# A change to a kernel

A Trainium2 kernel in Tile. Each change is traced through the code before it is run; then its result is given, and at the end why.

## The inputs

From the reference program:

~~~python
kernel_name = 'mk_gnn_ffn_d4_gnn_r32_202eb6'
~~~

The reference program's inputs, by name, type and shape:

~~~text
x: float32 [3125, 256]
src: int32 [50000]
dst: int32 [50000]
L0_gnn_W: float32 [256, 256]
L0_gnn_att_src: float32 [4, 64]
L0_gnn_att_dst: float32 [4, 64]
L0_gnn_bias: float32 [256]
L0_ffn_router_w: float32 [8, 256]
L0_ffn_w1: float32 [8, 256, 256]
L0_ffn_b1: float32 [8, 256]
L0_ffn_w2: float32 [8, 256, 256]
L0_ffn_b2: float32 [8, 256]
L1_gnn_W1: float32 [256, 256]
L1_gnn_a1_src: float32 [4, 64]
L1_gnn_a1_dst: float32 [4, 64]
L1_gnn_W2: float32 [256, 256]
L1_gnn_a2_src: float32 [1, 256]
L1_gnn_a2_dst: float32 [1, 256]
L1_ffn_U_i: float32 [256, 256]
L1_ffn_V_i: float32 [256, 256]
L1_ffn_b_i: float32 [256]
L1_ffn_U_f: float32 [256, 256]
L1_ffn_V_f: float32 [256, 256]
L1_ffn_b_f: float32 [256]
L1_ffn_U_c: float32 [256, 256]
L1_ffn_V_c: float32 [256, 256]
L1_ffn_b_c: float32 [256]
L1_ffn_U_o: float32 [256, 256]
L1_ffn_V_o: float32 [256, 256]
L1_ffn_b_o: float32 [256]
L2_gnn_W1: float32 [256, 256]
L2_gnn_b1: float32 [256]
L2_gnn_W2: float32 [256, 256]
L2_gnn_b2: float32 [256]
L2_gnn_W3: float32 [256, 256]
L2_gnn_b3: float32 [256]
L2_ffn_Wr: float32 [256, 8]
L2_ffn_br: float32 [8]
L2_ffn_ln_g: float32 [8, 256]
L2_ffn_ln_b: float32 [8, 256]
L2_ffn_W1: float32 [8, 256, 1024]
L2_ffn_b1: float32 [8, 1024]
L2_ffn_W2: float32 [8, 1024, 256]
L2_ffn_b2: float32 [8, 256]
L3_gnn_W: float32 [256, 256]
L3_ffn_Wg: float32 [256, 8]
L3_ffn_bg: float32 [8]
L3_ffn_W1: float32 [8, 256, 512]
L3_ffn_b1: float32 [8, 512]
L3_ffn_W2: float32 [8, 512, 256]
L3_ffn_b2: float32 [8, 256]
~~~

## The kernel

This version passes the check below. Parts that the changes do not touch are left out, as marked.

~~~python
from contextlib import ExitStack
import concourse.bass as bass
import concourse.tile as tile
from concourse import mybir
from concourse.ap import dram_disjoint_views
from concourse._compat import with_exitstack
from concourse.masks import make_identity
F32 = mybir.dt.float32
I32 = mybir.dt.int32
BF16 = mybir.dt.bfloat16
FP16 = mybir.dt.float16
AF = mybir.ActivationFunctionType
ALU = mybir.AluOpType
AX = mybir.AxisListType
PSUM = bass.MemoryType.PSUM
DRAM = bass.MemoryType.DRAM
P = 128
N = 3125
NT = 25
NP = NT * P
LAST = N - (NT - 1) * P
D = 256
KD = D // P
NH, HC = 4, 64
E = 8
EP, ET = 125, 400
DUMP = NP * NP
GRP = 5
WIN, HALF = 16, 100
CAP, RUN, PICK = 384, 32, 25
# ... lines 31 to 39 stand in the diff
FOUR = 4
SLOTS = (2 * N + E * (P - 1)) // P
PE_ONLY, SP_ONLY = (mybir.EngineType.PE,), (mybir.EngineType.SP,)
GROUPS, CHUNK = 2, 49
ROUNDS = 5
PARTS = 3
SKIP = 20
TOL = 2.0**-16
EPS = 1e-5
NEG = -1.0e30
TINY = 1e-25
def spans(width):
    return [(t, min(width, NT - t)) for t in range(0, NT, width)]
def even_spans(width, tiles=NT):
    count = -(-tiles // width)
    cuts = [-(-tiles * i // count) for i in range(count + 1)]
    return [(a, b - a) for a, b in zip(cuts, cuts[1:])]
class Net:
    def __init__(self, ctx, tc, w, out):
        self.tc, self.nc, self.w, self.out = tc, tc.nc, w, out
        nc = tc.nc
        const = ctx.enter_context(tc.tile_pool(name="const", bufs=1))
        dram = ctx.enter_context(tc.tile_pool(name="dram", bufs=1, space=DRAM))
        self.x = const.tile([P, NT, D], F32, name="x")
        self.ident = const.tile([P, P], F32, name="ident")
        make_identity(nc, self.ident)
        self.ones = const.tile([P, P], F32, name="ones")
        nc.vector.memset(self.ones, 1.0)
        self.expo = const.tile([P, NT], F32, name="expo")
        nc.vector.memset(self.expo, -0.5)
        self.flags = const.tile([1, 7], F32, name="flags")
        nc.vector.memset(self.flags, 0.0)
        self.deg = const.tile([P, NT], F32, name="deg")
        self.real = const.tile([P, NT], F32, name="real")
        nc.vector.memset(self.real, 1.0)
        nc.vector.tensor_reduce(self.real[:, NT - 1 :], self.ident[:, 0:LAST], AX.X, ALU.add)
        self.slots = dram.tile([E * EACH, D + 1], F32, name="slots")
        self.results = dram.tile([2 * NP + SLOTS * P, D], F32, name="results")
        self.after = const.tile([P, P], F32, name="after")
        nc.gpsimd.affine_select(
            out=self.after, in_=self.ones, compare_op=ALU.is_gt, fill=0.0, base=0,
            pattern=[[1, P]], channel_multiplier=-1,
        )
        self.from_ = const.tile([P, GROUPED, MANY], I32, name="from")
        self.within = const.tile([P, GROUPED, MANY], BF16, name="within")
        self.places = const.tile([P, GROUP], F32, name="places")
        nc.gpsimd.iota(
# ... lines 87 to 92 stand in the diff
        ]
        self.ct = dram.tile([DUMP + P, 1], F32, name="ct")
        self.ct16 = dram.tile([DUMP, 1], BF16, name="ct16")
        self.ident16 = const.tile([P, P], BF16, name="ident16")
        nc.vector.tensor_copy(self.ident16, self.ident)
        self.slot_views = dram_disjoint_views(self.slots, 8)
        self.result_views = dram_disjoint_views(self.results, 4)
        self.use_table(self.ct16)
    def use_table(self, of):
        self.ctm = of[0:DUMP, :].rearrange("(t p d) o -> p t (d o)", p=P, d=NP)
    def pool(self, ctx, name, bufs, **kw):
        if "space" not in kw:
            kw["reuse_waits"] = "tile"
        return ctx.enter_context(self.tc.tile_pool(name=name, bufs=bufs, **kw))
    def load(self, pool, name, shape, rearrange=None, **kw):
        t = pool.tile(shape, F32, name=name)
# ... lines 109 to 111 left out
    def load_matrix(self, pool, name, cols):
        return self.load(pool, name, [P, KD, cols], "(k p) o -> p k o", p=P)
    def load_row(self, pool, name, cols):
        t = pool.tile([P, cols], F32, name=name)
        self.nc.sync.dma_start(t, self.w[name].to_broadcast([P, cols]))
# ... lines 117 to 121 left out
        for t0 in range(0, NT - 1, 6):
# ... lines 123 to 164 left out
    def inverse_root(self, pool, to, var):
        nc, shape = self.nc, list(to.shape)
# ... lines 167 to 178 left out
        pt = psum.tile([P, KD, P], F32, name="tp", padded_shape=[P, 512 // P, P])
# ... lines 180 to 183 left out
    def in_line(self, turn, use, ahead=2):
# ... lines 185 to 193 left out
    def edges_by_window(self, ctx, c, keep):
        nc = self.nc
        psum = self.pool(ctx, "tabps", 2, space=PSUM)
        dram = self.pool(ctx, "tabdram", 1, space=DRAM)
        edges = self.w["edges"]
# ... lines 199 to 202 left out
        runs = dram.tile([RUNS, 2 * P], I32, name="runs")
# ... lines 204 to 206 left out
        def number(name, pattern, rows=P, to=None, channel=0):
            shape = [rows] + [size for step, size in pattern]
            t = c.tile(shape, F32, name=name)
            nc.gpsimd.iota(
                t, pattern=pattern, base=0, channel_multiplier=channel,
                allow_small_or_imprecise_dtypes=True,
# ... lines 213 to 215 left out
            short = to.tile(shape, FP16, name=name + "s")
# ... lines 217 to 219 left out
        base = number("base", [[WIN * HALF, 2]], HALF, channel=WIN)
# ... lines 221 to 229 left out
        three = [EP, 2 * HALF, ET // PICK]
# ... lines 231 to 235 left out
        some = c.tile([EP, 2 * HALF], F32, name="some")
        nc.vector.tensor_reduce(some, below, AX.X, ALU.add)
        row = c.tile([HALF, 3], I32, name="row")
# ... lines 239 to 246 left out
        two = GROUP // WIN
# ... lines 248 to 251 left out
        for m, cut in ((HALF, slice(0, 2)), (GROUPED, slice(2, 3))):
# ... lines 253 to 259 left out
        rows = c.tile([HALF, 3, MANY], I32, name="rows")
        for j in range(MANY):
# ... lines 262 to 264 left out
        return runs, rows, (base, base32), psum
    def edges_by_column(self, c, keep, after, runs, rows, bases, psum):
        nc = self.nc
        raw = c.tile([HALF, 2, CAP, 2], I32, name="raw")
        raw32 = c.tile([GROUPED, MANY * P, 2], I32, name="rawgroup")
        with self.tc.issue_after(self.last_pow):
            for i in range(2):
                for j in range(TILES):
                    nc.gpsimd.indirect_dma_start(
                        out=raw[:, i, j * P : (j + 1) * P].rearrange("p e c -> p (e c)"),
                        out_offset=None, in_=runs,
                        in_offset=bass.IndirectOffsetOnAxis(ap=rows[:, i, j : j + 1], axis=0),
                    )
            for j in range(MANY):
                nc.gpsimd.indirect_dma_start(
                    out=raw32[:, j * P : (j + 1) * P].rearrange("p e c -> p (e c)"),
                    out_offset=None, in_=runs,
                    in_offset=bass.IndirectOffsetOnAxis(
                        ap=rows[:GROUPED, 2, j : j + 1], axis=0
# ... lines 284 to 288 left out
    def numbers_by_group(self, c, keep, raw, base, psum):
        nc = self.nc
        sides = [GROUPED, MANY * P]
        source = c.tile(sides, F32, name="source")
        nc.vector.tensor_copy(source, raw[:, :, 0])
        nc.vector.tensor_scalar(source, source, 0.0, None, op0=ALU.max)
        rel = c.tile(sides, F32, name="relgroup")
        nc.vector.tensor_copy(rel, raw[:, :, 1])
        nc.vector.tensor_scalar(rel, rel, base, None, op0=ALU.subtract)
        inside = c.tile(sides, F32, name="insidegroup")
        nc.vector.tensor_scalar(inside, rel, 0.0, None, op0=ALU.is_ge)
        nc.vector.scalar_tensor_tensor(
            inside, rel, float(GROUP), inside, op0=ALU.is_lt, op1=ALU.mult
        )
        self.found = keep.tile([GROUPED, 1], F32, name="found")
# ... lines 304 to 309 stand in the diff
                nc.tensor.transpose(
                    pt[:, j * GROUPED : (j + 1) * GROUPED], of[:, j * P : (j + 1) * P],
                    self.ident[:GROUPED, :GROUPED],
                )
            nc.vector.tensor_copy(
                to, pt[:, : MANY * GROUPED].rearrange("p (j w) -> p w j", w=GROUPED)
            )
    def numbers_by_column(self, c, keep, raw, base, psum):
        nc = self.nc
        sides = [HALF, 2, CAP]
        part = c.tile(sides, I32, name="part")
        low = c.tile(sides, F32, name="low")
        nc.vector.tensor_scalar(part, raw[:, :, :, 0], P - 1, None, op0=ALU.bitwise_and)
        nc.vector.tensor_copy(low, part)
        high = c.tile(sides, F32, name="high")
        nc.vector.tensor_scalar(part, raw[:, :, :, 0], 7, None, op0=ALU.logical_shift_right)
        nc.vector.tensor_copy(high, part)
        rel = c.tile(sides, F32, name="rel")
        nc.vector.tensor_copy(rel, raw[:, :, :, 1])
        for i in range(2):
            nc.vector.tensor_scalar(
                rel[:, i], rel[:, i], base[:, i : i + 1], None, op0=ALU.subtract
            )
        inside = c.tile(sides, F32, name="inside")
        nc.vector.tensor_scalar(inside, rel, 0.0, None, op0=ALU.is_ge)
        nc.vector.scalar_tensor_tensor(
            inside, rel, float(WIN), inside, op0=ALU.is_lt, op1=ALU.mult
        )
        key = c.tile(sides, F32, name="key")
        nc.vector.scalar_tensor_tensor(key, high, float(WIN), rel, op0=ALU.mult, op1=ALU.add)
        for t in (key, rel):
            nc.vector.scalar_tensor_tensor(t, t, 1.0, inside, op0=ALU.add, op1=ALU.mult)
            nc.vector.tensor_scalar(t, t, -1.0, None, op0=ALU.add)
        turned = []
        for name, of in (("relt", rel), ("lowt", low), ("keyt", key)):
            to = keep.tile([P, 2 * HALF, TILES], FP16, name=name)
            for i in range(2):
                pt = psum.tile([P, 512], F32, name="tabp")
                for j in range(TILES):
                    nc.tensor.transpose(
                        pt[:, j * HALF : (j + 1) * HALF], of[:, i, j * P : (j + 1) * P],
                        self.ident[:HALF, :HALF],
                    )
                nc.scalar.copy(
# ... lines 354 to 356 left out
            turned.append(to)
        self.relt, self.lowt, self.keyt = turned
    def count_degrees(self, ctx, c):
        nc = self.nc
        relt = self.relt
        one = self.pool(ctx, "tabdeg", 1, space=PSUM)
# ... lines 363 to 367 left out
        quarter = HALF // 10
        four = [P, quarter, 2 * WIN, 2 * TILES]
        pairs = relt.rearrange("p (q two) j -> p q (two j)", two=2)
        def some(q0):
            hot = c.tile(four, BF16, name=f"same{q0 // quarter % 2}")
            nc.vector.tensor_tensor(
                hot, pairs[:, q0 : q0 + quarter].unsqueeze(2).to_broadcast(four),
                self.rows32.unsqueeze(1).to_broadcast(four), op=ALU.is_equal,
            )
            for q in range(q0, q0 + quarter):
                t, r = divmod(q, 4)
                for j in range(2 * TILES):
                    nc.tensor.matmul(
                        pd[r * 32 : (r + 1) * 32, t : t + 1], hot[:, q - q0, :, j], self.ones16,
                        start=(j == 0), stop=(j == 2 * TILES - 1), tile_position=(0, r * 32),
                    )
        def sums():
# ... lines 385 to 403 left out
            left = self.flags[:, 5:6]
# ... lines 405 to 411 left out
        for t0, n in spans(4):
            pr = psum.tile([P, 512], F32, name="tp")
# ... lines 414 to 432 left out
                cols = out.tile([P, NT, block * WIN], BF16, name="cols")
# ... lines 434 to 484 left out
            before = c.tile([P, P], F32, name="before")
# ... lines 486 to 524 left out
                    rel = wk.tile([EP, block], F32, name="rel")
# ... lines 526 to 536 left out
    def degrees(self, ctx, c, wk, di):
        nc = self.nc
        psum = self.pool(ctx, "degpsum", 1, space=PSUM)
        iota = c.tile([P, P], F32, name="iota")
# ... lines 541 to 545 left out
        parts = []
        for name, op, value in (
            ("tile", ALU.logical_shift_right, 7), ("row", ALU.bitwise_and, P - 1)
        ):
            nc.vector.tensor_scalar(half, di, value, None, op0=op)
            part = c.tile([EP, ET], F32, name=name)
# ... lines 552 to 555 left out
        for t0 in range(0, ET, eight):
            hot = []
            for part, size in zip(parts, (NT, P)):
                three = [EP, eight, size]
# ... lines 560 to 571 left out
    def table_columns(self, pool, t0, n, width, loops, few=GRP):
        nc = self.nc
        groups = []
        for s in range(0, NT, few):
# ... lines 576 to 580 left out
            for t in range(t0, t0 + n):
                if loops and s <= t < s + m:
                    own = c[:, t - s, (t - t0) * P : (t - t0 + 1) * P]
# ... lines 584 to 590 left out
    def parted(self, pool, to, src, t0, n):
        nc = self.nc
        for j in range(0, n, 2):
            m = min(2, n - j)
            high, mid, low = [to[:, t0 + j : t0 + j + m, i, :] for i in range(PARTS)]
            left = pool.tile([P, 2, D], F32, name="left")[:, :m, :]
# ... lines 597 to 601 left out
    def parts(hs, s):
# ... lines 603 to 605 left out
    def attention_weights(self, pool, name, att, nh):
        nc, width = self.nc, D // nh
        all_ = pool.tile([P, KD, nh * (width + 2)], F32, name=name + "x")
        wt = all_.rearrange("p k (h c) -> p k h c", h=nh)
        for k in range(KD):
            nc.sync.dma_start(
                wt[:, k, :, :width],
                self.w[name][k * P : (k + 1) * P, :].rearrange("p (h c) -> p h c", h=nh),
            )
        for i, a in enumerate(att):
            row = self.load_row(pool, a, D).rearrange("p (h c) -> p h c", h=nh)
            prod = pool.tile([P, KD, nh, width], F32, name=a + "prod")
            nc.vector.tensor_mul(
                prod, wt[:, :, :, :width], row.unsqueeze(1).to_broadcast([P, KD, nh, width])
            )
            nc.vector.tensor_reduce(wt[:, :, :, width + i], prod, AX.X, ALU.add)
        return all_
    def values(self, psum, xt, wt, hv, t):
        ph = psum.tile([P, 512], F32, name="tp")
        cols = wt.shape[-1]
        self.product(ph[:, :cols], xt, wt)
        self.nc.scalar.copy(hv[:, t].rearrange("p h c -> p (h c)"), ph[:, :cols])
    def prepare(self, pool, psum, name, nh, hv, rows):
        nc, width = self.nc, D // nh
        three = [P, NT, nh]
        sources, targets = hv[:, :, :, width], hv[:, :, :, width + 1]
        most = pool.tile([P, nh], F32, name=name + "most")
        nc.vector.tensor_reduce(most, sources.rearrange("p t h -> p h t"), AX.X, ALU.max)
        pt = psum.tile([P, 512], F32, name="tp")
        nc.tensor.transpose(pt[:nh, :P], most, self.ident)
        top = pool.tile([nh, 1], F32, name=name + "top")
        nc.vector.tensor_reduce(top, pt[:nh, :P], AX.X, ALU.max)
        diag = pool.tile([nh, nh], F32, name=name + "diag")
        nc.vector.tensor_scalar(diag, self.ident[:nh, :nh], top, None, op0=ALU.mult)
        pm = psum.tile([P, 512], F32, name="tp")
        nc.tensor.matmul(pm[:, :nh], self.ones[:nh, :], diag, start=True, stop=True)
        nc.vector.tensor_copy(most, pm[:, :nh])
        m = most.unsqueeze(1).to_broadcast(three)
        u = pool.tile(three, F32, name=name + "u")
        nc.vector.tensor_sub(u, m, sources)
        nc.vector.tensor_scalar(u, u, 0.0, None, op0=ALU.max)
        target = pool.tile(three, F32, name=name + "target")
        nc.vector.tensor_add(target, m, targets)
        small, source = sources, targets
        nc.scalar.activation(small, u, AF.Exp, scale=-0.2)
        nc.scalar.activation(source, u, AF.Exp, scale=-0.8)
        nc.scalar.activation(target, target, AF.Exp, scale=-0.8)
        nc.vector.tensor_scalar(target, target, 1.0, None, op0=ALU.min)
        for t0, n in spans(5):
            vals = hv[:, t0 : t0 + n, :, :width]
            nc.vector.tensor_mul(
                vals, vals,
                small[:, t0 : t0 + n, :].unsqueeze(3).to_broadcast([P, n, nh, width]),
            )
            self.put_rows(rows, hv.rearrange("p t h c -> p t (h c)")[:, t0 : t0 + n], t0, n)
# ... lines 661 to 676 stand in the diff
                nc.tensor.transpose(
                    pq[:, j * P : (j + 1) * P],
                    target[:, t0 + j, h : h + 1].to_broadcast([P, P]), self.ident,
                )
            nc.scalar.copy(q[:, h, : n * P], pq[:, : n * P])
        return q
    def sweep(self, ctx, name, nh, psum, hv, target, begin, step, finish, apart):
        nc = self.nc
        wide, two = 4, min(nh, 2)
        cpool = self.pool(ctx, name + "c", 4)
        qpool = self.pool(ctx, name + "q", 2)
        vpool = self.pool(ctx, name + "v", 5)
        def target_rows(t0, n):
            return self.target_rows(qpool, psum, target, t0, n, wide)
        chunks = even_spans(wide, apart.start)
        steps = 0
        q, rest = target_rows(*chunks[0]), []
        apart.rest = rest
        for i, (t0, n) in enumerate(chunks):
            w = n * P
            cols = self.table_columns(cpool, t0, n, wide * P, False)
            acc = begin(n)
            for s in range(NT):
                v = []
                for h in range(nh):
                    if h % two == 0:
                        pair = vpool.tile([P, two, wide * P], F32, name="v")
                    to = pair[:, h % two, :w]
                    nc.vector.scalar_tensor_tensor(
                        to, q[:, h, :w], hv[:, s, h, D // nh + 1 : D // nh + 2], cols[s],
# ... lines 707 to 711 left out
                apart.upto(steps / (apart.start * NT))
                for _ in range(apart.pace):
                    if rest and s > 0:
                        rest.pop(0)()
                if s == NT - 6 and i + 1 < len(chunks):
                    following = target_rows(*chunks[i + 1])
            rest += finish(t0, n, acc)
            q = following
        apart.upto(2)
        while rest:
            rest.pop(0)()
    def missed(self, pool, psum, name, den, need, flag):
        nc = self.nc
        nh = den.shape[-1]
        low = pool.tile([P, NT, nh], F32, name=name + "low")
        nc.vector.tensor_scalar(low, den, TINY, None, op0=ALU.is_gt)
        nc.vector.tensor_scalar(low, low, -1.0, 1.0, op0=ALU.mult, op1=ALU.add)
        nc.vector.tensor_mul(low, low, need.unsqueeze(2).to_broadcast([P, NT, nh]))
        count = pool.tile([P, 1], F32, name=name + "count")
        nc.vector.tensor_reduce(count, low, AX.XY, ALU.add)
        pc = psum.tile([P, 512], F32, name="tp")
        nc.tensor.matmul(pc[:1, :1], count, self.ones[:, 0:1], start=True, stop=True)
        nc.vector.tensor_copy(self.flags[:, flag : flag + 1], pc[:1, :1])
    def attend4(self, ctx, name, psum, hv, target, loops, need, flag, done, rows, times,
                ready=None):
        nc = self.nc
        nh = NH
        one = self.pool(ctx, name + "one", 1)
        two = self.pool(ctx, name + "two", 2)
        accp = self.pool(ctx, name + "acc", 1, space=PSUM)
        small, source = hv[:, :, :, HC], hv[:, :, :, HC + 1]
        dens = one.tile([P, NT, nh], F32, name=name + "dens")
        if loops:
            own = one.tile([P, NT, nh], F32, name=name + "own")
# ... lines 746 to 748 left out
        def begin(n):
            return [accp.tile([P, 512], F32, name=f"acc{i}") for i in range(3)]
# ... lines 751 to 772 left out
        def numbers(t, num, inv):
            if loops:
                mine = two.tile([P, nh, HC], F32, name="mine")
# ... lines 776 to 795 left out
                pd = psum.tile([P, 4, P], F32, name="tp")
# ... lines 797 to 801 left out
                pn = psum.tile([P, 512], F32, name="tp")
# ... lines 803 to 818 left out
    def attend1(self, ctx, name, psum, hv, need, flag, done, rows, times):
        nc = self.nc
        one = self.pool(ctx, name + "one", 1)
        two = self.pool(ctx, name + "two", 2)
        accp = self.pool(ctx, name + "acc", 5, space=PSUM)
        target = self.prepare(one, psum, name, 1, hv, rows)
        dens = one.tile([P, NT, 1], F32, name=name + "dens")
        def begin(n):
            return [accp.tile([P, 512], F32, name="acc") for j in range(n)]
# ... lines 828 to 850 left out
    def gnn0(self, experts):
        nc, x = self.nc, self.x
        with ExitStack() as ctx:
# ... lines 854 to 858 left out
            with ExitStack() as inner:
# ... lines 860 to 866 left out
                work = self.pool(early, "tabwork", 1)
                edges = self.edges_by_window(inner, work, keep)
                pw = self.pool(early, "g0projwork", 4)
                psum = self.pool(early, "g0projps", 4, space=PSUM)
# ... lines 871 to 885 left out
                self.edges_by_column(work, keep, xts["normed"], *edges)
                target = self.prepare(prep, psum, "g0a", NH, hv, self.scored[0])
                early.close()
                self.table(keep)
            experts.begin(ctx)
            for load in experts.open_weights(0):
                load()
            def done(t, num, inv):
                rows = wk.tile([P, NH, HC], F32, name="rows")
                for h in range(NH):
                    nc.scalar.mul(rows[:, h, :], num[:, h, :], inv[:, h : h + 1])
                r = rows.rearrange("p h c -> p (h c)")
                nc.vector.tensor_add(r, r, bias)
                grown = wk.tile([P, D], F32, name="grown")
                nc.scalar.activation(grown, r, AF.Exp)
                nc.scalar.activation(r, r, AF.Relu)
                nc.vector.tensor_add(x[:, t, :], x[:, t, :], r)
                nc.vector.scalar_tensor_tensor(
                    x[:, t, :], grown, 1.0, x[:, t, :], op0=ALU.min, op1=ALU.add
                )
            with ExitStack() as inner:
# ... lines 907 to 913 stand in the diff
        nc, x = self.nc, self.x
        with ExitStack() as ctx:
            c = self.pool(ctx, "g1const", 1)
            need = c.tile([P, NT], F32, name="need")
            nc.vector.tensor_scalar(need, self.deg, 1.0, None, op0=ALU.is_gt)
            hv2 = c.tile([P, NT, 1, D + 2], F32, name="g1bhv")
            wt2 = self.attention_weights(
                c, "L1_gnn_W2", [f"L1_gnn_a2_{side}" for side in ("src", "dst")], 1
            )
            with ExitStack() as first:
# ... lines 924 to 926 left out
                with ExitStack() as inner, self.tc.using_default_side("right"):
                    pc = self.pool(inner, "g1proj", 1)
                    pw = self.pool(inner, "g1projwork", 4)
                    psum = self.pool(inner, "g1projps", 6, space=PSUM)
# ... lines 931 to 941 left out
                psum = self.pool(first, "g1aps", 3, space=PSUM)
                def between(t, num, inv):
                    rows = wk.tile([P, NH, HC], F32, name="rows")
                    for h in range(NH):
                        nc.scalar.activation(
                            rows[:, h, :], num[:, h, :], AF.Relu, scale=inv[:, h : h + 1]
                        )
                    xt = wk.tile([P, KD, P], F32, name="ht")
                    return [
                        lambda: self.transposed(psum, xt, rows.rearrange("p h c -> p (h c)")),
                        lambda: self.values(psum, xt, wt2, hv2, t),
                    ]
# ... lines 954 to 960 stand in the diff
                    x[:, t, :], num, inv, x[:, t, :], op0=ALU.mult, op1=ALU.add
                )
            with ExitStack() as inner:
                psum = self.pool(inner, "g1bps", 2, space=PSUM)
                self.attend1(
                    inner, "g1b", psum, hv2, need, 3, done, self.scored[2],
                    (THIRD, 25.1, 16.0, 219.0, 1),
                )
    def project(self, pool, psum, xt, t, wt, att, nh, hv, scores):
        nc = self.nc
        ph = psum.tile([P, 512], F32, name="tp")
        self.product(ph[:, :D], xt, wt)
        vals = hv[:, t, :, 0:HC]
        nc.scalar.copy(vals, ph[:, :D].rearrange("p (h c) -> p h c", c=HC))
        a_src, a_src02, a_dst = scores
        for a, to in ((att[0], a_src), (att[1], a_dst)):
            prod = pool.tile([P, NH, HC], F32, name="prod")
            nc.vector.tensor_mul(prod, vals, a.rearrange("p (h c) -> p h c", c=HC))
            if nh == NH:
                nc.vector.tensor_reduce(to[:, t, :], prod, AX.X, ALU.add)
            else:
                nc.vector.tensor_reduce(to[:, t, :], prod, AX.XY, ALU.add)
        nc.vector.tensor_scalar(a_src02[:, t, :], a_src[:, t, :], -0.2, None, op0=ALU.mult)
    def attend(self, ctx, name, nh, loops, hv, scores, done):
        nc = self.nc
        a_src, a_src02, a_dst = scores
        wide = 3
        cw = wide * P
        cpool = self.pool(ctx, name + "c", 6)
        one = self.pool(ctx, name + "one", 1)
        two = self.pool(ctx, name + "two", 2)
        accp = self.pool(ctx, name + "acc", 1, space=PSUM)
        psum = self.pool(ctx, name + "ps", 3, space=PSUM)
        for t0, n in spans(wide):
            w = n * P
            cols = self.table_columns(cpool, t0, n, cw, loops)
            best = one.tile([P, nh, cw], F32, name="best")
            for s in range(NT):
                off = two.tile([P, cw], F32, name="off")
                nc.vector.tensor_scalar(
                    off[:, :w], cols[s], 0.0, NEG, op0=ALU.is_equal, op1=ALU.mult
# ... lines 1002 to 1010 left out
            top = one.tile([P, wide, nh], F32, name="top")
            for j in range(n):
                pt = psum.tile([P, nh, P], F32, name="tp", padded_shape=[P, NH, P])
# ... lines 1014 to 1028 left out
                    pt = psum.tile([P, 512], F32, name="tp")
# ... lines 1030 to 1062 left out
                pt = psum.tile([P, NH, HC + 1], F32, name="tp", padded_shape=[P, NH, P])
# ... lines 1064 to 1071 left out
                rows = two.tile([P, NH, HC], F32, name="rows")
# ... lines 1073 to 1149 left out
    def convolve(self, cpool, accp, loops, hs, done, apart=None):
        wide = 4
        dense = apart.start if apart else NT
        step = 0
        for t0, n in even_spans(wide, dense):
# ... lines 1155 to 1178 left out
    def convolve_rows(self, cpool, accp, loops, hs, done, ready, loads, apart=None):
        nc = self.nc
        wide = 2
        dense = apart.start if apart else NT
        step, waiting = 0, []
        def later(t0, n):
            for lag, piece in ready(t0, n):
                waiting.append((step + lag, piece))
            waiting.sort(key=lambda entry: entry[0])
        if apart:
            apart.later = later
        for t0 in range(0, dense, wide):
# ... lines 1191 to 1206 left out
            for s in range(NT):
# ... lines 1208 to 1217 left out
                while waiting and waiting[0][0] <= step:
                    waiting.pop(0)[1]()
# ... lines 1220 to 1226 left out
        for _, piece in loads + waiting:
            piece()
    def gcn(self, name, weights, biases, loops, experts, gather=True):
# ... lines 1230 to 1254 left out
                some = c.tile([P, NT], F32, name="some")
# ... lines 1256 to 1279 left out
                ph = psum.tile([P, 512], F32, name="tp")
# ... lines 1281 to 1294 left out
                    po = psum.tile([P, 512], F32, name="tp")
# ... lines 1296 to 1311 left out
                    pt = psum.tile([P, 512], F32, name="tp")
# ... lines 1313 to 1358 left out
    def recurrence(self, name, general=False):
        nc, x = self.nc, self.x
        Q, R, NG = 4, 32, 3
        J = D // Q
# ... lines 1363 to 1365 left out
        with ExitStack() as ctx:
# ... lines 1367 to 1412 left out
            with ExitStack() as inner:
# ... lines 1414 to 1425 left out
                def round_(begin=0):
# ... lines 1427 to 1447 left out
                    for s in range(begin, L):
                        for g in range(G):
# ... lines 1450 to 1466 left out
                            now = wk.tile([P, J], F32, name=f"cell{g}")
# ... lines 1468 to 1483 left out
                    for g in range(G):
                        for i, now in enumerate((h[g], cell[g])):
                            nc.vector.tensor_sub(moved[:, i, g, :], now, ends[:, i, g, :])
                            nc.vector.tensor_copy(ends[:, i, g, :], now)
# ... lines 1488 to 1491 left out
                nc.vector.tensor_reduce(last, self.ident[:, R - 1 :: R], AX.X, ALU.add)
# ... lines 1493 to 1499 left out
                count = wk.tile([P, 1], F32, name="count")
                nc.vector.tensor_reduce(count, moved, AX.XYZ, ALU.add)
                pc = pst.tile([P, 512], F32, name="pc")
                nc.tensor.matmul(pc[:1, :1], count, self.ones[:, 0:1], start=True, stop=True)
                nc.vector.tensor_copy(self.flags[:, 4:5], pc[:1, :1])
            with ExitStack() as inner:
# ... lines 1506 to 1512 left out
                psum = self.pool(inner, name + "outps", 4, space=PSUM)
                for t in range(NT):
                    po = psum.tile([P, 512], F32, name="po")
                    for k in range(KD):
                        nc.tensor.transpose(
                            po[:, k * P : (k + 1) * P], hall[:, k, t * P : (t + 1) * P], self.ident
                        )
                    xs = x[:, t, :].rearrange("p (q k r) -> p k q r", k=KD, r=R)
                    nc.vector.tensor_add(
                        xs, xs, po[:, :D].rearrange("p (k q r) -> p k q r", k=KD, r=R)
# ... lines 1523 to 1554 stand in the diff
    def upto(self, share):
# ... lines 1556 to 1590 stand in the diff
        for i, piece in enumerate(self.done(t, acc)):
            self.waiting.append((self.now + 4.0 * (i + 1), piece))
        self.waiting.sort(key=lambda entry: entry[0])
class Gathered:
    def __init__(self, net, places, rows, hs, loops, start, each, delay, whole, done):
        self.net, self.rows, self.hs, self.loops, self.done = net, rows, hs, loops, done
        self.pool, self.hots, self.psum = places
        self.start, self.each, self.delay, self.whole = start, each, delay, whole
        self.todo = [
            (t, g, j) for t in range(start, NT) for j in range(MANY) for g in range(QUAD)
        ]
        self.got, self.next = [], start
        self.fetch(BEHIND)
    @staticmethod
    def pools(net, ctx, name):
        return (
            net.pool(ctx, name + "edge", BEHIND), net.pool(ctx, name + "hot", 1),
            net.pool(ctx, name + "edgeacc", 1, space=PSUM),
        )
    def fetch(self, upto):
        for t, g, j in self.todo[len(self.got) : upto]:
            tile = self.pool.tile([P, D], F32, name="edge")
            index = self.net.from_[:, (t - APART) * QUAD + g, j : j + 1]
            self.net.nc.gpsimd.indirect_dma_start(
                out=tile, out_offset=None, in_=self.rows,
                in_offset=bass.IndirectOffsetOnAxis(ap=index, axis=0),
            )
            self.got.append(tile)
    def upto(self, share):
        while self.next < NT and (
            self.delay + (self.next + 1 - self.start) * self.each <= share * self.whole
# ... lines 1622 to 1624 left out
    def tile(self, t):
        net, nc = self.net, self.net.nc
        four = [P, QUAD * MANY, GROUP]
        hot = self.hots.tile(four, F32, name="hot")
        w = (t - APART) * QUAD
        within = net.within[:, w : w + QUAD, :].rearrange("p g j -> p (g j)")
        nc.vector.tensor_tensor(
            hot, within.unsqueeze(2).to_broadcast(four),
            net.places.unsqueeze(1).to_broadcast(four), op=ALU.is_equal,
        )
        acc = self.psum.tile([P, 512], F32, name="edgeacc")
        if self.loops:
            for i, part in enumerate(net.parts(self.hs, t)):
                nc.tensor.matmul(
                    acc[:, :D], net.unit(self.hs), part, start=(i == 0), stop=False,
                    skip_group_check=True,
                )
        base = (t - self.start) * QUAD * MANY
        for j in range(MANY):
            for g in range(QUAD):
                n = base + j * QUAD + g
                nc.tensor.matmul(
                    acc[g * GROUP : (g + 1) * GROUP, :D], hot[:, g * MANY + j, :], self.got[n],
                    start=(j == 0 and not self.loops), stop=(j == MANY - 1),
                    tile_position=(0, g * GROUP), skip_group_check=True,
                )
                self.fetch(n + 1 + BEHIND)
        self.done(t, acc[:, :D])
class Experts:
    def __init__(self, net, ctx, name, hid, router, w1, b1, w2, b2, bias=None, gain=None,
                 shift=None, keep_tokens=False, weighted=True, store=False,
                 few=2):
        self.net, self.nc, self.tc, self.name, self.hid = net, net.nc, net.tc, name, hid
        self.names = (w1, w2)
        self.own, self.keep, self.weighted, self.store = gain is not None, keep_tokens, weighted, store
        nc = self.nc
        self.ctx, self.few, self.mats = ctx, few, [None, None]
# ... lines 1662 to 1666 left out
        three = [P, NT, E]
# ... lines 1668 to 1673 left out
        self.upto = c.tile([P, E], F32, name="upto")
        nc.gpsimd.iota(
            self.first, pattern=[[EACH, E]], base=0, channel_multiplier=0,
            allow_small_or_imprecise_dtypes=True,
        )
        self.place = c.tile([P, 1], F32, name="place")
        nc.gpsimd.iota(
            self.place, pattern=[[0, 1]], base=0, channel_multiplier=1,
            allow_small_or_imprecise_dtypes=True,
        )
        self.rows_to = c.tile([P, NT, 2], F32, name="rowsto")
        nc.gpsimd.iota(
            self.rows_to, pattern=[[2 * P, NT], [1, 2]], base=0, channel_multiplier=2,
            allow_small_or_imprecise_dtypes=True,
# ... lines 1688 to 1697 left out
        for i, (each, base) in enumerate(((FOUR, 0), (P // FOUR, 0), (P // FOUR, P))):
            number = c.tile([P, E], F32, name=f"number{i}")
            nc.gpsimd.iota(
                number, pattern=[[-each, E]], base=base, channel_multiplier=1,
                allow_small_or_imprecise_dtypes=True,
# ... lines 1703 to 1718 left out
        self.earlier = c.tile([P, E, E], F32, name="earlier")
# ... lines 1720 to 1722 left out
    def begin(self, ctx):
        self.wk = self.net.pool(ctx, self.name + "front", 2)
        self.big = self.net.pool(ctx, self.name + "frontrows", 4 // self.few)
        self.nc.vector.tensor_copy(self.upto, self.first)
        self.sent = 0
    def open_weights(self, which):
        nc, size = self.nc, 2 * self.hid
# ... lines 1730 to 1755 left out
        nc, net, wk, x = self.nc, self.net, self.wk, self.net.x
# ... lines 1757 to 1759 left out
        got = {}
        def norm():
            rows = got["rows"] = self.big.tile([P, few, 2, D + 1], F32, name="rows")
# ... lines 1763 to 1778 left out
            pl = psum.tile([P, 512], F32, name="tp")
# ... lines 1780 to 1801 left out
            pr = psum.tile([P, 512], F32, name="tp")
# ... lines 1803 to 1822 left out
            nc.vector.tensor_copy(got["rows"][:, :n, :, D], self.rows_to[:, ts, :])
# ... lines 1824 to 1850 left out
                zeros = self.big.tile([P, few, 2, D + 1], F32, name="rows")
# ... lines 1852 to 1877 left out
        count = pool.tile([P, E], F32, name="count")
# ... lines 1879 to 1882 left out
        tiles = pool.tile([P, E], F32, name="tiles")
# ... lines 1884 to 1888 left out
        three = [P, SLOTS, E]
# ... lines 1890 to 1894 left out
        experts = pool.tile([P, E], F32, name="experts")
# ... lines 1896 to 1914 left out
        left = pool.tile([P, SLOTS], F32, name="left")
# ... lines 1916 to 1920 left out
        nc.vector.tensor_scalar(self.valid, left, self.place, None, op0=ALU.is_gt)
# ... lines 1922 to 1934 left out
        nc.vector.tensor_scalar(start, start, float(P), None, op0=ALU.mult)
# ... lines 1936 to 1943 left out
        three = [P, NT, E]
# ... lines 1945 to 1958 left out
            mine = pool.tile(three, F32, name="mine")
# ... lines 1960 to 1968 left out
        nc, net, tc, x = self.nc, self.net, self.tc, self.net.x
        hid = self.hid
        nhc = hid // P
        wide = min(hid, 512)
# ... lines 1973 to 2008 left out
                pt = psum.tile([P, 512], F32, name="tp")
# ... lines 2010 to 2022 left out
                to = st["to"] = wk.tile([P, 1], I32, name="to")
# ... lines 2024 to 2059 left out
                py = psy.tile([P, 512], F32, name="py")
# ... lines 2061 to 2073 left out
                pt = psum.tile([P, 512], F32, name="tp")
# ... lines 2075 to 2077 left out
                pb = psum.tile([P, 512], F32, name="tp")
# ... lines 2079 to 2089 left out
                got = rp.tile([P, 3, 2, D], F32, name="got")
# ... lines 2091 to 2160 left out
    net = Net(ctx, tc, w, out)
# ... lines 2162 to 2196 left out
    for name, parts in (
        ("f0", ["L0_ffn_b1"]), ("f2", ["L2_ffn_b1", "L2_ffn_ln_g", "L2_ffn_ln_b"]),
        ("f3", ["L3_ffn_b1"]),
    ):
# ... lines 2201 to 2203 left out
    for part, to in (("U", "lstm_u"), ("V", "lstm_v"), ("b", "lstm_b")):
        gate = [a[f"L1_ffn_{part}_{g}"].reshape(-1, *quarters) for g in gates]
        a[to] = np.stack(gate, axis=2)
    edges = np.stack([a["src"], a["dst"]], axis=1)
    more = (RUNS - 1) * RUN + P - len(edges)
# ... lines 2209 to 2228 left out
~~~

## The check

Each version is built for the chip and then run in the instruction-level simulator with its race detector on. The run must end, and the outputs must be finite and agree with the reference within bounds. A version can fail by a data race, a semaphore race, a deadlock, NaN or inf, wrong values, a read of memory that it has not written, or a refusal by the build. The simulator fills memory that was never written with NaN and refuses most reads of bytes that still belong to an earlier tile. Tile gives a tile its slot at its first write; tiles of one tag take their slots in the order in which the code first writes them, while other ready work may be reordered; a deadlock over slots is found when the kernel is built.

## Change 1, to the kernel above

~~~diff
--- before.py
+++ after.py
@@ -31,9 +31,10 @@
 TILES = CAP // P
 GROUP, MANY = 32, 5
 QUAD = P // GROUP
-APART = 8
-FIRST, SECOND, THIRD, CONV = APART, 12, 17, 19
+APART = 12
+FIRST, SECOND, THIRD, CONV = 12, 12, 17, 19
 GROUPED = (NT - APART) * QUAD
+AHEAD = 6
 BEHIND = 20
 RUNS = -(-(EP * ET // RUN + 1 + (MANY - 1) * (P // RUN)) // 16) * 16
 EACH = NP + P
@@ -87,6 +88,17 @@
             self.places, pattern=[[1, GROUP]], base=0, channel_multiplier=0,
             allow_small_or_imprecise_dtypes=True,
         )
+        self.within32 = const.tile([P, 1], F32, name="within32")
+        for g in range(QUAD):
+            nc.gpsimd.iota(
+                self.within32[g * GROUP : (g + 1) * GROUP, :], pattern=[[0, 1]], base=0,
+                channel_multiplier=1, allow_small_or_imprecise_dtypes=True,
+            )
+        self.quarter = const.tile([P, QUAD], BF16, name="quarter")
+        nc.vector.memset(self.quarter, 0.0)
+        for g in range(QUAD):
+            nc.vector.memset(self.quarter[g * GROUP : (g + 1) * GROUP, g : g + 1], 1.0)
+        self.turned = dram.tile([GROUPED * GROUP, MANY * P], BF16, name="turned")
         self.rows = [dram.tile([NP, D], F32, name=f"rows{i}") for i in range(4)]
         self.scored = [
             dram.tile([NP, D + 2 * nh], F32, name=f"scored{i}") for i, nh in enumerate((NH, NH, 1))
@@ -304,6 +316,12 @@
         nc.vector.tensor_reduce(self.found, inside, AX.X, ALU.add)
         nc.vector.scalar_tensor_tensor(rel, rel, 1.0, inside, op0=ALU.add, op1=ALU.mult)
         nc.vector.tensor_scalar(rel, rel, -1.0, None, op0=ALU.add)
+        short = c.tile(sides, BF16, name="short")
+        nc.vector.tensor_copy(short, rel)
+        nc.sync.dma_start(
+            self.turned.rearrange("(w r) e -> w r e", r=GROUP),
+            short.unsqueeze(1).to_broadcast([GROUPED, GROUP, MANY * P]),
+        )
         for of, to in ((source, self.from_), (rel, self.within)):
             pt = psum.tile([P, 512], F32, name="tabp")
             for j in range(MANY):
@@ -661,16 +679,7 @@
         return target
     def target_rows(self, pool, psum, target, t0, n, wide):
         nc, nh = self.nc, target.shape[-1]
-        q = pool.tile([P, nh, wide * P], F32, name=f"q{wide}")
-        if n == 1:
-            pq = psum.tile([P, 512], F32, name="tp")
-            for h in range(nh):
-                nc.tensor.transpose(
-                    pq[:, h * P : (h + 1) * P], target[:, t0, h : h + 1].to_broadcast([P, P]),
-                    self.ident,
-                )
-            nc.scalar.copy(q[:, :, :P], pq[:, : nh * P].rearrange("p (h d) -> p h d", h=nh))
-            return q
+        q = pool.tile([P, nh, wide * P], F32, name="q")
         for h in range(nh):
             pq = psum.tile([P, 512], F32, name="tp")
             for j in range(n):
@@ -907,7 +916,7 @@
                 psum = self.pool(inner, "g0aps", 3, space=PSUM)
                 self.attend4(
                     inner, "g0a", psum, hv, target, True, self.real, 1, done, self.scored[0],
-                    (FIRST, 28.8, -24.0, 500.0, 2), experts.front,
+                    (FIRST, 30.0, -24.0, 420.0, 2), experts.front,
                 )
                 experts.plan(self.pool(inner, "g0plan", 1))
     def gnn1(self):
@@ -954,7 +963,7 @@
                 target = self.prepare(c1, psum, "g1a", NH, hv1, self.scored[1])
                 self.attend4(
                     first, "g1a", psum, hv1, target, False, need, 2, between, self.scored[1],
-                    (SECOND, 25.1, 16.0, 380.0, 1),
+                    (SECOND, 25.1, 16.0, 355.0, 1),
                 )
             def done(t, num, inv):
                 nc.vector.scalar_tensor_tensor(
@@ -1523,32 +1532,55 @@
                     )
 class GatheredAttention:
     def __init__(self, net, ctx, name, psum, rows, target, times, done):
-        self.net, self.rows, self.target, self.done, self.psum = net, rows, target, done, psum
+        self.net, self.rows, self.done, self.psum = net, rows, done, psum
         self.start, each, delay, self.whole, self.pace = times
-        self.nh = target.shape[-1]
-        self.edges = net.pool(ctx, name + "edge", 5)
+        self.nh = nh = target.shape[-1]
+        self.edges = net.pool(ctx, name + "edge", AHEAD)
         self.work = net.pool(ctx, name + "edgework", 2)
-        self.qs = net.pool(ctx, name + "edgeq", 1)
-        self.accp = net.pool(ctx, name + "edgeacc", 2 if self.nh > 1 else 1, space=PSUM)
-        self.got, self.waiting = [], []
+        self.accp = net.pool(ctx, name + "edgeacc", 2 if nh > 1 else 1, space=PSUM)
+        one = net.pool(ctx, name + "edgeone", 1)
+        count = NT - self.start
+        parts = one.tile([P, count, PARTS, nh], BF16, name="parts")
+        left = one.tile([P, count, nh], F32, name="left")
+        target = target[:, self.start :, :]
+        high, mid, low = [parts[:, :, i, :] for i in range(PARTS)]
+        nc = net.nc
+        nc.vector.tensor_copy(high, target)
+        nc.vector.tensor_sub(left, target, high)
+        nc.vector.tensor_copy(mid, left)
+        nc.vector.tensor_sub(low, left, mid)
+        four = [P, count, QUAD, PARTS * nh]
+        own = one.tile(four, BF16, name="own")
+        nc.vector.tensor_mul(
+            own, parts.rearrange("p t i h -> p t (i h)").unsqueeze(2).to_broadcast(four),
+            net.quarter.unsqueeze(1).unsqueeze(3).to_broadcast(four),
+        )
+        self.own = own.rearrange("p t g c -> p t (g c)")
+        self.got, self.columns, self.waiting = [], {}, []
         for t in range(self.start, NT):
             now, state = delay + (t - self.start) * each, {}
-            for g in range(QUAD):
+            for j in range(MANY):
                 self.waiting.append(
-                    (now + (g + 1) / QUAD * each,
-                     lambda t=t, g=g, state=state: self.group(t, g, state))
+                    (now + (j + 1) / MANY * each,
+                     lambda t=t, j=j, state=state: self.some(t, j, state))
                 )
             self.waiting.append((now + each + 6.0, lambda t=t, state=state: self.end(t, state)))
         self.waiting.sort(key=lambda entry: entry[0])
-        self.fetch(5)
+        self.fetch(AHEAD)
     def fetch(self, upto):
         nc, nh = self.net.nc, self.nh
-        for n in range(len(self.got), min(upto, (NT - self.start) * QUAD)):
-            tile = self.edges.tile([P, MANY, D + 2 * nh], F32, name="edge")
-            for j in range(MANY):
-                index = self.net.from_[:, (self.start - APART) * QUAD + n, j : j + 1]
+        for n in range(len(self.got), min(upto, (NT - self.start) * MANY)):
+            t, j = self.start + n // MANY, n % MANY
+            if j == 0:
+                to = self.columns[t] = self.work.tile([P, MANY * P], BF16, name="columns")
+                nc.sync.dma_start(
+                    to, self.net.turned[(t - APART) * P : (t - APART + 1) * P, :]
+                )
+            tile = self.edges.tile([P, QUAD, D + 2 * nh], F32, name="edge")
+            for g in range(QUAD):
+                index = self.net.from_[:, (t - APART) * QUAD + g, j : j + 1]
                 nc.gpsimd.indirect_dma_start(
-                    out=tile[:, j, :], out_offset=None, in_=self.rows,
+                    out=tile[:, g, :], out_offset=None, in_=self.rows,
                     in_offset=bass.IndirectOffsetOnAxis(ap=index, axis=0),
                 )
             self.got.append(tile)
@@ -1556,35 +1588,60 @@
         self.now = share * self.whole
         while self.waiting and self.waiting[0][0] <= self.now:
             self.waiting.pop(0)[1]()
-    def group(self, t, g, state):
-        net, nc, nh, width = self.net, self.net.nc, self.nh, D // self.nh
-        if g == 0:
-            state["q"] = net.target_rows(self.qs, self.psum, self.target, t, 1, 1)
-            state["acc"] = self.accp.tile([P, 512], F32, name="edgeacc")
-        n = (t - self.start) * QUAD + g
-        rows = self.got[n].rearrange("p j (h c) -> p j h c", h=nh)
-        three, four = [P, MANY, GROUP], [P, MANY, nh, GROUP]
-        hot = self.work.tile(three, F32, name="hot")
+    def begin(self, t, state):
+        net, nc, nh, work = self.net, self.net.nc, self.nh, self.work
+        four = [P, QUAD * MANY, GROUP]
+        hot = state["hot"] = work.tile(four, F32, name="hot")
+        w = (t - APART) * QUAD
+        within = net.within[:, w : w + QUAD, :].rearrange("p g j -> p (g j)")
         nc.vector.tensor_tensor(
-            hot, net.within[:, (t - APART) * QUAD + g, :].unsqueeze(2).to_broadcast(three),
-            net.places.unsqueeze(1).to_broadcast(three), op=ALU.is_equal,
-        )
-        m = self.work.tile(four, F32, name="weight")
-        nc.vector.tensor_tensor(
-            m, state["q"][:, :, g * GROUP : (g + 1) * GROUP].unsqueeze(1).to_broadcast(four),
-            rows[:, :, :, width + 1].unsqueeze(3).to_broadcast(four), op=ALU.max,
-        )
-        nc.vector.tensor_mul(m, m, hot.unsqueeze(2).to_broadcast(four))
+            hot, within.unsqueeze(2).to_broadcast(four),
+            net.places.unsqueeze(1).to_broadcast(four), op=ALU.is_equal,
+        )
+        columns = self.columns.pop(t)
+        nc.vector.tensor_scalar(columns, columns, net.within32, None, op0=ALU.is_equal)
+        pq = self.psum.tile([P, 512], F32, name="tp")
+        size = PARTS * nh
         for j in range(MANY):
-            for h in range(nh):
-                at = h * (width + 2)
-                nc.tensor.matmul(
-                    state["acc"][g * GROUP : (g + 1) * GROUP, at : at + width + 1],
-                    m[:, j, h, :], rows[:, j, h, : width + 1],
-                    start=(j == 0 and h == 0), stop=(j == MANY - 1),
-                    tile_position=(0, g * GROUP), skip_group_check=True,
-                )
-        self.fetch(n + 1 + 5)
+            nc.tensor.matmul(
+                pq[:, j * QUAD * size : (j + 1) * QUAD * size],
+                columns[:, j * P : (j + 1) * P], self.own[:, t - self.start], start=True,
+                stop=True,
+            )
+        factor = state["factor"] = work.tile([P, MANY, QUAD, nh], F32, name="factor")
+        nc.vector.tensor_reduce(
+            factor.rearrange("p j g h -> p (j g) h"),
+            pq[:, : MANY * QUAD * size].rearrange("p (e i h) -> p e h i", i=PARTS, h=nh),
+            AX.X, ALU.add,
+        )
+        state["acc"] = self.accp.tile([P, 512], F32, name="edgeacc")
+    def some(self, t, j, state):
+        nc, nh, width = self.net.nc, self.nh, D // self.nh
+        if j == 0:
+            self.begin(t, state)
+        n = (t - self.start) * MANY + j
+        rows = self.got[n].rearrange("p g (h c) -> p g h c", h=nh)
+        factor = state["factor"][:, j]
+        nc.vector.tensor_max(factor, factor, rows[:, :, :, width + 1])
+        if j % 2:
+            for g in range(QUAD):
+                for h in range(nh):
+                    part = rows[:, g, h, : width + 1]
+                    nc.scalar.mul(part, part, factor[:, g, h : h + 1])
+        else:
+            part = rows[:, :, :, : width + 1]
+            nc.vector.tensor_mul(
+                part, part, factor.unsqueeze(3).to_broadcast([P, QUAD, nh, width + 1])
+            )
+        cols = nh * (width + 2)
+        for g in range(QUAD):
+            nc.tensor.matmul(
+                state["acc"][g * GROUP : (g + 1) * GROUP, :cols],
+                state["hot"][:, g * MANY + j, :], self.got[n][:, g, :],
+                start=(j == 0), stop=(j == MANY - 1), tile_position=(0, g * GROUP),
+                skip_group_check=True,
+            )
+        self.fetch(n + 1 + AHEAD)
     def end(self, t, state):
         nh = self.nh
         acc = state["acc"][:, : D + 2 * nh].rearrange("p (h c) -> p h c", h=nh)
~~~

### Trace

**Step 1. Hunks.**
- Constants: `APART` and `FIRST` go from 8 to 12, so `GROUPED` = 13*4 = 52 (it was 68). `AHEAD = 6` is new.
- `Net.__init__`: new SBUF tiles `within32` [128,1] and `quarter` [128,4] BF16; new DRAM tile `turned` [1664,640] BF16.
- `numbers_by_group`: new tile `short` [52,640] BF16 and one DMA on sync into `turned`.
- `target_rows`: the `n == 1` branch goes; the tag `q4` becomes `q`.
- Two `times` tuples change.
- `GatheredAttention`: new tiles `parts`, `left`, `own`, `columns`, `factor`; `hot` grows; `weight` and the pool `edgeq` go; `edge` becomes [P,QUAD,D+2nh] with 6 slots; `group` becomes `begin` and `some`.

**Step 2. Does the smaller `GROUPED` keep every index in range?** The last index into `from_` is (24-12)*4+3 = 51, of 52. `pt[:, : MANY * GROUPED]` is 260 columns of 512. THIRD = 17 and CONV = 19 start at groups 20 and 28. The lines that compute `rows` for groups are left out; the visible ones take sizes from `GROUPED`. In range.

**Step 3. New constants.** Each `iota` into `within32` covers 32 partitions from 0, 32, 64 or 96 with base 0, giving 0..31 per quarter. `quarter` is zeroed whole and then set to 1.0 at column g for quarter g. All bytes are written before any read.

**Step 4. Layout of `turned`.** `short` copies `rel` after the -1.0 step, so its values are integers -1..31, exact in BF16. The source view is [52,32,640] with step 0 in the middle, all partitions in dim 0; a repeated source is allowed (the Trainium skill's DMA page says a source may repeat, only a destination may not). Row w*32+r, column j*128+p therefore holds the target number of edge p in block (w,j). The load `turned[(t - APART) * P : ...]` takes rows 0..127 for t=12 and 1536..1663 for t=24: partition g*32+r. The dtype is BF16 on both sides, so no cast on the sync queue. Write and read are of one tracked DRAM tile.

**Step 5. The splitting of `target`.** `high`, `mid` and `low` are BF16 slices of `parts`; each residue is formed from F32 `left`. Three 8-bit parts cover an fp32 mantissa. `own` = `parts` times 0 or 1, with shapes [128,13,4,12] from [128,13,1,12] and [128,1,4,1]. Exact and fully written.

**Step 6. The select matmul.** After `is_equal` with `within32`, `columns[g*32+r, j*128+p]` is 1 where edge p of (g,j) aims at row r. lhsT is [128,128], rhs [128,48], both BF16. The output row p, column g*12+i*4+h, is the part i of the edge's own target; other quarters are zeroed by `quarter`. For j=0 the columns are 0..47, j=4 gives 192..239, below 512, in one bank. Does each `start=True` spoil the earlier j? It clears bits and not data (PSUM page), and every matmul is its own closed group with disjoint columns. The reduction view "p (e i h) -> p e h i" has e = j*4+g, matching `factor` as "(j g) h". The sum is fp32.

**Step 7. Same weights as before?** Before: max(q, source)*hot against rows 0..width. Now `factor` = max(target, source) scales columns 0..width, and the one-hot matmul sums them. Padding edges have an all-zero column, hence factor 0, then max with a finite source; their `hot` row is zero. The column width+1 is summed too, finite, and the visible `end` only reshapes it. For odd j, 16 `scalar.mul` operations with [128,1] F32 scales; for even j one `tensor_mul` with [128,4,4,65]. Both are SBUF, legal, and complete before the matmul by tile tracking.

**Step 8. Accumulation.** Output `acc[g*32:(g+1)*32, :264]`, `tile_position=(0, g*32)`; K=128, so there is one row tile. `start=(j == 0)` clears only that quadrant, and the four g have different quadrants. `hot` index g*5+j agrees with "p g j -> p (g j)". Sums come out whole.

**Step 9. Slots of `edge` and `columns`.** The opening fetch fills n=0..5, which needs `columns` for t=12 (n=0) and t=13 (n=5): two slots. `some` at n calls `fetch(n + 7)`, adding n+6, which takes the slot of edge n, whose last matmul was just traced. At n=4 it adds n=10, the third `columns`, taking the slot of t=12; `begin(12)`, at n=0, read that. At the end n=64, the bound 65 stops it. No circle here.

**Step 10. The single `edgeacc` slot when nh == 1.** Is the new order dangerous? In attend1 each=25.1: the old first group of t+1 fell at each+6.275, after `end(t)` at each+6. Now `some(t+1, 0)` falls at each+5.02, before `end(t)`. So the first write of acc(t+1) is traced before acc(t)'s readers in `end(t)`. This blocks only the first write: the `end` readers need acc(t)'s matmuls, all traced earlier. Between the two entries lie `begin`, the scaling and one fetch; `begin`'s `tp` tile is read by its reduction without `edgeacc`, and the later `edge` gather waits for acc(t+1) but nothing in `end(t)` reads it. Other ready work may overtake, so the reader proceeds and frees the slot. The body of attend1's finishing code is left out (lines 828 to 850), which leaves some doubt. In attend4 there are two slots, and a tie at 6.0 for each=30 is harmless.

**Step 11. PSUM banks.** attend4: 3 acc + 3 `tp` + 2 = 8. attend1: 5 + 2 + 1 = 8. The change adds no PSUM tile beyond `tp`, already counted.

**Step 12. SBUF.** attend4 before: 26400 + 6400 + 2048 = 34848 bytes; after: 25344 + 8320 + 1768 = 35432. The constant tiles lose 480 bytes and gain little. attend1 grows by roughly 4 KiB and `short` adds 1280 bytes to the early work pool; the totals cannot be formed.

**Step 13. Sweep with 12 dense tiles.** `even_spans(4, 12)` gives (0,4), (4,4), (8,4). In this sweep `target_rows` is now called only with these; `q` is fully written per head for n*128 columns. The gathered part covers 12..24, and `apart.upto(2)` drains all entries (up to 372, plus pieces) at 840. Every tile is covered once.

**Step 14. Weighing.** No certain fault appears. The riskiest new access is acc(t+1) in the one-slot pool ahead of `end(t)`; it closes because `end(t)` reads only `state["acc"]` of t, filled by matmuls traced before. Second is the unformed SBUF total. The forecast is that the version passes, with a slot deadlock as the chief remaining danger.

Verdict before the run: it passes the check (chance of passing: 75 in 100).

### Result

The version passed the check. It also gave the right result on a Trainium2 chip.

## Why change 1 passed

A near version failed with a data race:

~~~text
PsumBankConflict: PSUM bank conflict (core 0): PE WRITE(tp_2638) and the earlier PE WRITE(tp_2638) both use PSUM bank 2, partitions 0-31, and nothing orders them: the earlier instruction is PE instruction #2267 and engine PE is only synchronized with PE instructions through #2261. PSUM collision: two Tensor Engine matmuls from different row tiles (stationary operands at SBUF partitions 0 and 32, tiling mode 32x128) write the same PSUM bank quadrant (partitions 0-127 and 0-127) without ordering. The PE array runs different row tiles of one tiling mode concurrently; on trn2 this is NRT error 1004 (PSUM_COLLISION) at 4 or more fp32 columns per matmul and silently wrong sums at 1-2 columns.
[cut]
~~~

From that version to this one (the hunks that bear on the fault; one other is left out):

~~~diff
--- before.py
+++ after.py
@@ -95,4 +95,8 @@
                 channel_multiplier=1, allow_small_or_imprecise_dtypes=True,
             )
+        self.quarter = const.tile([P, QUAD], BF16, name="quarter")
+        nc.vector.memset(self.quarter, 0.0)
+        for g in range(QUAD):
+            nc.vector.memset(self.quarter[g * GROUP : (g + 1) * GROUP, g : g + 1], 1.0)
         self.turned = dram.tile([GROUPED * GROUP, MANY * P], BF16, name="turned")
         self.rows = [dram.tile([NP, D], F32, name=f"rows{i}") for i in range(4)]
@@ -1544,4 +1550,11 @@
         nc.vector.tensor_copy(mid, left)
         nc.vector.tensor_sub(low, left, mid)
+        four = [P, count, QUAD, PARTS * nh]
+        own = one.tile(four, BF16, name="own")
+        nc.vector.tensor_mul(
+            own, parts.rearrange("p t i h -> p t (i h)").unsqueeze(2).to_broadcast(four),
+            net.quarter.unsqueeze(1).unsqueeze(3).to_broadcast(four),
+        )
+        self.own = own.rearrange("p t g c -> p t (g c)")
         self.got, self.columns, self.waiting = [], {}, []
         for t in range(self.start, NT):
@@ -1591,11 +1604,9 @@
         size = PARTS * nh
         for j in range(MANY):
-            for g in range(QUAD):
-                at, mine = (j * QUAD + g) * size, slice(g * GROUP, (g + 1) * GROUP)
-                nc.tensor.matmul(
-                    pq[:, at : at + size], columns[mine, j * P : (j + 1) * P],
-                    self.parts[mine, t].rearrange("p i h -> p (i h)"), start=True, stop=True,
-                    tile_position=(g * GROUP, 0), skip_group_check=True,
-                )
+            nc.tensor.matmul(
+                pq[:, j * QUAD * size : (j + 1) * QUAD * size],
+                columns[:, j * P : (j + 1) * P], self.own[:, t - self.start], start=True,
+                stop=True,
+            )
         factor = state["factor"] = work.tile([P, MANY, QUAD, nh], F32, name="factor")
         nc.vector.tensor_reduce(
~~~

It holds because each of the five select matmuls in `begin` contracts over all 128 partitions: `columns[:, j * P : (j + 1) * P]` against `self.own[:, t - self.start]`. One full-height stationary operand leaves no second row tile to run beside it. The quarters are kept apart by data instead: `net.quarter` zeroes `own` wherever the partition's quarter differs from the column block, so block g sums only the 32 rows of quarter g.

The near version sliced both operands with `columns[mine, ...]` and `self.parts[mine, t]` at `tile_position=(g * GROUP, 0)`: four row tiles, all writing all 128 partitions of the one bank of `pq`. Its message names that: two PE writes to `tp_2638`, bank 2, stationary operands at partitions 0 and 32, mode 32x128, nothing ordering them. The rule is stated by the message and by the Trainium skill's page on PSUM: different row tiles may not write one bank and quadrant at once, and the hardware does not arbitrate. Disjoint columns did not help.

The `edgeacc` matmuls keep a `tile_position`, but `(0, g * GROUP)` makes them column tiles with K = 128, each in its own quadrant.

The trace in hindsight. The forecast was right. Step 6 decided it: "lhsT is [128,128], rhs [128,48]", one bank, with `own` zeroed outside each quarter. It asked whether `start=True` spoils earlier blocks, but did not ask about row tiles on `pq`, the risk the near version met; only step 8 counts row tiles, for `acc`. Recounted and right: 52 groups, 34848 and 35432 bytes, eight banks twice, and +5.02 against +6 in step 10. The run settles step 10's slot doubt, which rested partly on left-out lines, and step 12's unformed space totals: both fit. The chip run also gave the right result.

To carry over. When a matmul is cut into 32-row pieces or such pieces are merged, check the row half of `tile_position` and the operands' start partitions: different row tiles of one tiling mode must not write one PSUM bank and quadrant unordered, even at disjoint columns. Where they are merged into one K = 128 matmul, check that zeros in an operand keep the quarters apart.
